# A change to a kernel

A Trainium2 kernel in raw Bass. Each change is traced through the code before it is run; then its result is given, and at the end why.

## The inputs

From the reference program:

~~~python
kernel_name = 'mk_adaln_d1_jaxref_r4_3e44fa'
_drawn_inputs = setup_inputs
def setup_inputs(seed: int=0):
    np.random.seed(seed)
    _w = jnp.asarray
    def _L0_attn_setup():
        import jax, jax.numpy as jnp
        import numpy as np
        DIM = 256
        HEADS = 16
        HEAD_DIM = DIM // HEADS
        ROPE_BASE = 500000.0
        SCALE = HEAD_DIM ** (-0.5)
        def _rope_cos_sin(T, dtype=jnp.float32):
            inv_freq = 1.0 / ROPE_BASE ** (jnp.arange(0, HEAD_DIM, 2, dtype=jnp.float32) / HEAD_DIM)
            t = jnp.arange(T, dtype=jnp.float32)
            freqs = t[:, None] * inv_freq[None, :]
            emb = jnp.concatenate([freqs, freqs], axis=-1)
            return (jnp.cos(emb).astype(dtype), jnp.sin(emb).astype(dtype))
        def _rotate_half(x):
            x1, x2 = jnp.split(x, 2, axis=-1)
            return jnp.concatenate([-x2, x1], axis=-1)
        def _apply_rope(x, cos, sin):
            return x * cos + _rotate_half(x) * sin
        key = jax.random.key(seed)
        k1, k2, k3 = jax.random.split(key, 3)
        B, T = (4, 1024)
        x = jax.random.normal(k1, (B, T, DIM), dtype=jnp.float32)
        W_qkv = jax.random.normal(k2, (DIM, 3 * DIM), dtype=jnp.float32) * DIM ** (-0.5)
        W_out = jax.random.normal(k3, (DIM, DIM), dtype=jnp.float32) * DIM ** (-0.5)
        return {'x': x, 'W_qkv': W_qkv, 'W_out': W_out}
    _L0_attn_in = _L0_attn_setup()
    def _L0_ffn_setup():
        import jax, jax.numpy as jnp
        import numpy as np
        E = 8
        K = 2
        CF = 1.25
        key = jax.random.key(seed)
        kx, kr, kg, ku, kd = jax.random.split(key, 5)
        D, F = (256, 1024)
        x = jax.random.normal(kx, (4, 512, D), dtype=jnp.float32)
        router_w = 0.02 * jax.random.normal(kr, (E, D), dtype=jnp.float32)
        wg = jax.random.normal(kg, (E, D, F), dtype=jnp.float32) / np.sqrt(D)
        wu = jax.random.normal(ku, (E, D, F), dtype=jnp.float32) / np.sqrt(D)
        wd = jax.random.normal(kd, (E, F, D), dtype=jnp.float32) / np.sqrt(F)
        return {'x': x, 'router_w': router_w, 'wg': wg, 'wu': wu, 'wd': wd}
    _L0_ffn_in = _L0_ffn_setup()
    _L0_c = _w((lambda *s: np.random.randn(*s).astype(np.float32) * 0.05)(2, 256))
    _L0_wmod = _w((lambda *s: np.random.randn(*s).astype(np.float32) * 0.05)(256, 6 * 256) * 256 ** (-0.5))
    _d = {'L0_attn_x': _L0_attn_in['x'], 'L0_attn_W_qkv': _L0_attn_in['W_qkv'], 'L0_attn_W_out': _L0_attn_in['W_out'], 'L0_ffn_router_w': _L0_ffn_in['router_w'], 'L0_ffn_wg': _L0_ffn_in['wg'], 'L0_ffn_wu': _L0_ffn_in['wu'], 'L0_ffn_wd': _L0_ffn_in['wd'], 'L0_c': _L0_c, 'L0_wmod': _L0_wmod}
    _x0 = _d['L0_attn_x']
    _d['L0_attn_x'] = jax.random.normal(jax.random.fold_in(jax.random.key(seed), 1), (2, 2048, 256), dtype=_x0.dtype)
    del _x0
    return _d
def setup_inputs(seed=0):
    import zlib
    import numpy as np
    out = dict(_drawn_inputs(seed))
    spreads = {}
    factors = {'L0_attn_W_qkv': 7.195, 'L0_attn_W_out': 6.558}
    for name, (base, spread) in spreads.items():
        noise = np.random.default_rng([zlib.crc32(name.encode()), seed]).standard_normal(out[name].shape)
        drawn = base * np.exp(spread * noise) if base else spread * noise
        out[name] = jnp.asarray(drawn.astype(out[name].dtype))
    for name, factor in factors.items():
        out[name] = (out[name] * factor).astype(out[name].dtype)
    return out
~~~

## The kernel

This version passes the check below. Parts that the changes do not touch are left out, as marked.

~~~python
from contextlib import ExitStack
import concourse.bass as bass
from concourse import mybir
P = 128
F32, F32R = mybir.dt.float32, mybir.dt.float32r
BF16, I32 = mybir.dt.bfloat16, mybir.dt.int32
ALU = mybir.AluOpType
ACT = mybir.ActivationFunctionType
AX = mybir.AxisListType.X
B, T, D = 2, 2048, 256
H, HD = 16, 16
HALF = HD // 2
N = B * T
NT = N // P
TB = NT // B
KC = D // P
HC = H // KC
E, TOPK, F = 8, 2, 1024
CAP = int(1.25 * N / E)
CT = CAP // P
XG = -(-CT // 2)
FC = F // P
HCAP = CAP // 2
WU = 5 * P + P
LAG = TB + 2
LN_EPS, DEN_EPS, TOPW_EPS, GATE_MIN = 1e-5, 1e-6, 1e-6, 0.25
TOP_BIT = 29
SEARCH = 6
NV = 5
XF = 4
FAR = 1 << 20
class Step:
    def __init__(self, k, j, rep):
        self.k, self.j, self.rep = k, j, rep
    def t(self, off):
        return self.k * 2 + (self.j + off)
    def par(self, off):
        return (self.j + off) % 2
    def half(self, off):
        return self.k + (self.j + off) // 2
def wait(eng, sem, value):
    if isinstance(value, int) and value <= 0:
        return
    assert isinstance(value, int) or bass.sinput_min_value(value) > 0
    eng.wait_ge(sem, value)
def wait_apart(eng, sem, value, apart):
    wait(eng, sem, value)
    eng.sem_inc(apart, 1)
def steps(eng, emit, segments):
    for lo, hi, looped in segments:
        if looped:
            with eng.Fori(lo // 2, hi // 2) as k:
                emit(Step(k, 0, lo))
                emit(Step(k, 1, lo + 1))
        else:
            for s in range(lo, hi):
                emit(Step(s // 2, s % 2, s))
ATT = [(-3, 4, False), (4, TB - 2, True), (TB - 2, TB + 8, False), (TB + 8, NT - 4, True),
       (NT - 4, NT + 6, False), (NT + 6, NT + TB, True), (NT + TB, NT + TB + 7, False)]
def alone(s):
    return s.rep >= NT + 6
def stages(s):
    r = s.rep
    u = r - LAG
    on = lambda t: 0 <= t < NT
    return dict(xload=on(r + 4), stats=on(r + 3), norm=on(r + 2), trh=on(r + 1), qkv=on(r), feat=on(r - 1), kv=on(r - 2),
                qload=on(u + 1), xrload=on(u), att=on(u), proj=on(u - 1), scale2=on(u - 2), second=on(u - 3),
                trh2=on(u - 4), logit=on(u - 5))
def build_program(nc, x, w_qkv, w_out, router, wg, wu, wd, c, wmod, rope, consts, out):
# ... lines 70 to 72 left out
    h2_rows = nc.dram_tensor("h2_rows", (N, D), F32, kind="Internal").ap()
    h2_t = h2_rows.rearrange("(n p) d -> n p d", p=P)
    q_store = nc.dram_tensor("q_store", (NT, P, D), F32, kind="Internal").ap()
    mod_store = nc.dram_tensor("mod_store", (B, 4, D), F32, kind="Internal").ap()
    with ExitStack() as ctx:
        def sb(name, shape, dt=F32):
            return ctx.enter_context(nc.sbuf_tensor(name, shape, dt))
        def sem(name):
            return ctx.enter_context(nc.semaphore(name))
        bank = [ctx.enter_context(nc.psum_tensor(f"bank{i}", [P, 512], F32)) for i in range(8)]
# ... lines 83 to 88 left out
        before = sb("before", [P, P], BF16)
        ones_b = sb("ones_b", [P, P], BF16)
        ones_f = sb("ones_f", [P, P])
        zeros = sb("zeros", [1, 512], BF16)
        rope_sb = sb("rope_sb", [P, TB, 3 * HALF])
        router_sb = sb("router_sb", [E, D])
        routerT = sb("routerT", [P, KC, E])
        c_sb = sb("c_sb", [B, D])
# ... lines 97 to 101 left out
        gate_sgn = sb("gate_sgn", [B, 2, D])
        mod_all = sb("mod_all", [P, B, 4, D])
        pad = sb("pad", [1, HALF])
        half_neg = sb("half_neg", [P, 1])
# ... lines 106 to 142 left out
        w_b = [sb(f"w_b{i}", [P, B, CT]) for i in range(2)]
        w_raw = sb("w_raw", [P, FC, WU])
        w_h, w_l = sb("w_h", [P, FC, WU], F32R), sb("w_l", [P, FC, WU], F32R)
        own = ExitStack()
        def sa(name, shape, dt=F32):
            return own.enter_context(nc.sbuf_tensor(name, shape, dt))
        wmod_sb = sa("wmod_sb", [P, KC, 6 * D])
        wqkv_sb = sa("wqkv_sb", [P, KC, 3 * D])
        wout_sb = sa("wout_sb", [P, KC, D])
        wout_g = [sa(f"wout_g{b}", [P, KC, D]) for b in range(B)]
        x_in = [sa(f"x_in{i}", [P, D]) for i in range(2)]
# ... lines 154 to 185 left out
        gw = sb("gw", [P, CT, D])
        xo, yo = sb("xo", [P, CT, D]), sb("yo", [P, CT, D])
        qk_ps = bank[0][:, :]
        v_ps = bank[1][:, 0:D]
        h2T_ps = bank[6][:, 0:D]
        o_ps = bank[2][:, 0:KC * (P + HC)].rearrange("p (c n) -> p c n", c=KC)
        lg_ps = [bank[6][:, D:D + E], bank[4][:, 0:E]]
        kv_ps = bank[3][:, 0:KC * (P + 1)].rearrange("p (c n) -> p c n", c=KC)
        hT_ps = bank[4][:, 0:D].rearrange("p (c n) -> p c n", c=KC)
        qT_ps = bank[5][:, 0:D]
        oT_ps = [bank[7][:, 0:D], bank[5][:, 0:D]]
        y_ps = bank[7][:, D:2 * D]
        row_ps = (bank[2][0:B, :], bank[7][0:B, :])
        ld_c, ld_mod, ld_const, ld_w = sem("ld_c"), sem("ld_mod"), sem("ld_const"), sem("ld_w")
        ld_rest, st_mod, ld_all = sem("ld_rest"), sem("st_mod"), sem("ld_all")
        ld_x, ld_q, ld_xr = ([sem(f"{n}{i}") for i in range(2)] for n in ("ld_x", "ld_q", "ld_xr"))
        st_q, st_x2, st_h2 = ([sem(f"{n}{i}") for i in range(2)] for n in ("st_q", "st_x2", "st_h2"))
        pe_pre, act_pre, dve_pre, pool_pre = sem("pe_pre"), sem("act_pre"), sem("dve_pre"), sem("pool_pre")
        link_s, plink_s = sem("link_s"), sem("plink_s")
        bn1, ag1, stat1, pow1, scale1, norm1 = (sem(n) for n in ("bn1", "ag1", "stat1", "pow1", "scale1", "norm1"))
        tr_h, hT_d, qk_done, qkv_done, neg_d = (sem(n) for n in ("tr_h", "hT_d", "qk_done", "qkv_done", "neg_d"))
        rope_m, rope_d, v_done, exp_d, feat_d = (sem(n) for n in ("rope_m", "rope_d", "v_done", "exp_d", "feat_d"))
        tr_q, qT_d, kv_d, kvb_d, kvb_link = (sem(n) for n in ("tr_q", "qT_d", "kv_d", "kvb_d", "kvb_link"))
        o_d, dmax, drec, att_d = sem("o_d"), sem("dmax"), sem("drec"), sem("att_d")
        tr_o, oT_d, y_d, x2_d = sem("tr_o"), sem("oT_d"), sem("y_d"), sem("x2_d")
        bn2, ag2, stat2, pow2, scale2 = (sem(n) for n in ("bn2", "ag2", "stat2", "pow2", "scale2"))
        norm2, pm2, h2_d = sem("norm2"), sem("pm2"), sem("h2_d")
        tr_h2, h2T_d, lg_d, lgc = sem("tr_h2"), sem("h2T_d"), sem("lg_d"), sem("lgc")
        iota_d = sem("iota_d")
# ... lines 215 to 218 left out
        facts_d, look_d, got_d, fin_l, idx_d = (sem(n) for n in ("facts_d", "look_d", "got_d", "fin_l", "idx_d"))
        raw_a, raw_b, sp_h, sp_l = sem("raw_a"), sem("raw_b"), sem("sp_h"), sem("sp_l")
        ga_d = [sem(f"ga_d{g}") for g in range(XG)]
        trx_d, xh_d, xl_d = sem("trx_d"), sem("xh_d"), sem("xl_d")
        gu_d, silu_d, hid_d, hh_d, hl_d, dn_d = (sem(n) for n in ("gu_d", "silu_d", "hid_d", "hh_d", "hl_d", "dn_d"))
        y_tile, wb_l, wb_d = sem("y_tile"), sem("wb_l"), sem("wb_d")
        gw0_d, gw_d, xo_d, ym_d, yo_d, sc_d = (sem(n) for n in ("gw0_d", "gw_d", "xo_d", "ym_d", "yo_d", "sc_d"))
        apart = sem("apart")
        block = ctx.enter_context(nc.Block())
        @block.sync
        def _(sp):
            sp.dma_start(c_sb[:, :], c).then_inc(ld_c, 16)
            sp.dma_start(const_sb[:, :], consts).then_inc(ld_c, 16)
            sp.dma_start(x_in[0][:, :], xt[0]).then_inc(ld_x[0], 16)
            sp.dma_start(x_in[1][:, :], xt[1]).then_inc(ld_x[1], 16)
            wm = wmod.rearrange("(c p) n -> p c n", p=P)
            sp.dma_start(wmod_sb[:, :, 0:2 * D], wm[:, :, 0:2 * D]).then_inc(ld_mod, 16)
            sp.dma_start(wqkv_sb[:, :, :], w_qkv.rearrange("(c p) n -> p c n", p=P)).then_inc(ld_w, 16)
            sp.dma_start(rope_sb[:, :, :], rope.rearrange("(n p) d -> p n d", p=P)).then_inc(ld_const, 16)
            sp.dma_start(wmod_sb[:, :, 2 * D:], wm[:, :, 2 * D:]).then_inc(ld_rest, 16)
            sp.dma_start(router_sb[:, :], router).then_inc(ld_rest, 16)
            sp.dma_start(wout_sb[:, :, :], w_out.rearrange("(c p) n -> p c n", p=P)).then_inc(ld_rest, 16)
            def load_weights(e, lo, done):
                hi = lo + FC // 2
                for k in range(KC):
                    for w, at in ((wg, 0), (wu, 2 * P)):
                        src = w[e, k * P:(k + 1) * P, :].rearrange("p (f n) -> p f n", n=P)
                        sp.dma_start(w_raw[:, lo:hi, at + k * P:at + (k + 1) * P], src[:, lo:hi, :]).then_inc(done, 16)
                sp.dma_start(w_raw[:, lo:hi, 4 * P:], wd[e].rearrange("(f p) n -> p f n", p=P)[:, lo:hi, :])\
                    .then_inc(done, 16)
            def step(s):
                on = stages(s)
                if on["qload"]:
                    o = 1 - LAG
                    wait(sp, o_d, s.t(o - 1))
                    wait(sp, st_q[s.par(o)], (s.half(o) + 1) * 16)
                    sp.dma_start(q_in[s.par(o)][:, :], q_store[s.t(o)]).then_inc(ld_q[s.par(o)], 16)
                if on["xrload"]:
                    o = -LAG
                    wait(sp, x2_d, s.t(o - 1))
                    sp.dma_start(x_re[s.par(o)][:, :], xt[s.t(o)]).then_inc(ld_xr[s.par(o)], 16)
                if on["second"]:
                    o = -LAG - 3
                    wait(sp, h2_d, s.t(o + 1))
                    sp.dma_start(h2_t[s.t(o)], h2[s.par(o)][:, :]).then_inc(st_h2[s.par(o)], 16)
                if on["xload"] and s.rep >= -2:
                    wait(sp, norm1, s.t(3))
                    sp.dma_start(x_in[s.par(4)][:, :], xt[s.t(4)]).then_inc(ld_x[s.par(4)], 16)
                if on["kv"]:
                    wait(sp, qT_d, s.t(-1))
                    sp.dma_start(q_store[s.t(-2)], qT[s.par(-2)][:, :]).then_inc(st_q[s.par(-2)], 16)
                if on["proj"]:
                    o = -LAG - 1
                    wait(sp, x2_d, s.t(o + 1))
                    sp.dma_start(out_t[s.t(o)], x2[s.par(o)][:, :]).then_inc(st_x2[s.par(o)], 16)
                if s.rep == 3:
                    sp.wait_ge(dve_pre, 5)
                    sp.dma_start(mod_store, mod_row[:, :, :]).then_inc(st_mod, 16)
                if s.rep == TB - 2:
                    sp.wait_ge(st_mod, 16)
                    sp.dma_start(mod_all[:, :, :, :].rearrange("p b r d -> p (b r d)"),
                                 mod_store.rearrange("b r d -> (b r d)").partition_broadcast(P)).then_inc(ld_all, 16)
                if s.rep == TB + 2:
                    load_weights(0, 0, raw_a)
                if s.rep == TB + 3:
                    load_weights(0, FC // 2, raw_b)
            steps(sp, step, ATT)
            sp.wait_ge(sp_h, 4)
            sp.wait_ge(sp_l, 4)
            load_weights(1, 0, raw_a)
            def expert(e, last):
                if last >= 1:
                    return
                wait(sp, sp_h, e * FC + FC)
                wait(sp, sp_l, e * FC + FC)
                load_weights(e + 1, FC // 2, raw_b)
                if last == 0:
                    wait(sp, sp_h, e * FC + FC + FC // 2)
                    wait(sp, sp_l, e * FC + FC + FC // 2)
                    load_weights(e + 2, 0, raw_a)
            with sp.Fori(0, (E - 2) // 2) as k:
                expert(k * 2, 0)
# ... lines 301 to 303 left out
        def _(pool):
# ... lines 305 to 326 left out
            def step(s):
                on = stages(s)
                if on["norm"]:
                    wait(pool, stat1, s.t(3))
                    wait(pool, norm1, s.t(2))
                    nc.gpsimd.tensor_tensor(rs1[:, :], ve1[s.par(2)][:, :], half_neg[:, :], ALU.pow).then_inc(pow1, 1)
                    pool.wait_ge(pow1, s.t(3))
                    nc.gpsimd.tensor_tensor(sh1[:, :], nm1[s.par(2)][:, :], rs1[:, :], ALU.mult).then_inc(scale1, 1)
                if on["scale2"]:
                    o = -LAG - 2
                    wait(pool, stat2, s.t(o + 1))
                    wait(pool, norm2, s.t(o))
                    nc.gpsimd.tensor_tensor(rs2[:, :], ve2[s.par(o)][:, :], half_neg[:, :], ALU.pow).then_inc(pow2, 1)
                    pool.wait_ge(pow2, s.t(o + 1))
                    nc.gpsimd.tensor_tensor(sh2[:, :], nm2[s.par(o)][:, :], rs2[:, :], ALU.mult).then_inc(scale2, 1)
                if on["second"]:
                    o = -LAG - 3
                    b = (s.rep + o) // TB
                    if s.rep + o == 0:
                        pool.wait_ge(ld_all, 16)
                    wait(pool, norm2, s.t(o + 1))
                    wait(pool, h2_d, s.t(o))
                    nc.gpsimd.tensor_tensor(xm2[:, :], xn2[s.par(o)][:, :], mod_all[:, b, 2, :], ALU.mult).then_inc(pm2, 1)
                    pool.wait_ge(pm2, s.t(o + 1))
                    wait(pool, st_h2[s.par(o)], s.half(o) * 16)
                    wait(pool, tr_h2, s.t(o - 1))
                    nc.gpsimd.tensor_tensor(h2[s.par(o)][:, :], xm2[:, :], mod_all[:, b, 1, :], ALU.add)\
                        .then_inc(h2_d, 1)
                if on["qkv"]:
                    wait(pool, rope_m, s.t(1))
                    wait(pool, feat_d, s.t(-1))
                    nc.gpsimd.tensor_tensor(rot[s.par(0)][:, :], rot_a[:, :], rot_b[:, :], ALU.add).then_inc(rope_d, 1)
            steps(pool, step, ATT)
            wT = lambda a: a.rearrange("p n e -> p e n")
            pool.wait_ge(r_dve, 1)
            nc.gpsimd.tensor_copy(w_hi[:, :, :], wgt[:, :, :]).then_inc(r_pool, 1)
            pool.wait_ge(r_pool, 1)
            nc.gpsimd.tensor_tensor(w_r1[:, :, :], wgt[:, :, :], w_hi[:, :, :], ALU.subtract).then_inc(r_pool, 1)
            pool.wait_ge(r_pool, 2)
            nc.gpsimd.tensor_copy(w_mid[:, :, :], w_r1[:, :, :]).then_inc(r_pool, 1)
            pool.wait_ge(r_pool, 3)
            nc.gpsimd.tensor_tensor(w_r2[:, :, :], w_r1[:, :, :], w_mid[:, :, :], ALU.subtract).then_inc(r_pool, 1)
            pool.wait_ge(r_pool, 4)
            nc.gpsimd.tensor_copy(vals[:, :, :, 2], wT(w_hi[:, :, :])).then_inc(r_pool, 1)
            nc.gpsimd.tensor_copy(vals[:, :, :, 3], wT(w_mid[:, :, :])).then_inc(r_pool, 1)
            nc.gpsimd.tensor_copy(vals[:, :, :, 4], wT(w_r2[:, :, :])).then_inc(r_pool, 1)
            def split_low(e, f, count):
                raw = raw_a if f < FC // 2 else raw_b
                wait(pool, raw, (e + 1) * 5 * 16)
                wait(pool, sp_h, count + 1)
                nc.gpsimd.tensor_tensor(w_l[:, f, :], w_raw[:, f, :], w_h[:, f, :].bitcast(F32), ALU.subtract)\
                    .then_inc(sp_l, 1)
            for f in range(FC - 2):
                split_low(0, f, f)
            def gather(rows, dst, idx, done):
                for a in range(CT):
                    nc.gpsimd.indirect_dma_start(
                        out=dst[:, a, :], out_offset=None, in_=rows,
                        in_offset=bass.IndirectOffsetOnAxis(ap=idx[:, a:a + 1], axis=0))\
                        .then_inc(done[a // 2] if isinstance(done, list) else done, 16)
            for i in range(2):
                pool.wait_ge(st_h2[i], NT // 2 * 16)
                pool.wait_ge(st_x2[i], NT // 2 * 16)
# ... lines 390 to 415 left out
        def _(act):
# ... lines 417 to 420 left out
            def step(s):
                on = stages(s)
                if on["trh"]:
                    b = (s.rep + 1) // TB
                    if s.rep == -1:
                        act.wait_ge(dve_pre, 3)
                    wait(act, tr_h, s.t(2))
                    wait(act, qkv_done, s.t(0))
                    for k in range(KC):
                        ins = nc.scalar.activation(hT[s.par(1)][:, k, :], hT_ps[:, k, :], ACT.Identity,
                                                   bias=mod_col[:, 0, k, b:b + 1], scale=mod_col[:, 1, k, b:b + 1])
                    ins.then_inc(hT_d, 1)
                if on["norm"]:
                    wait(act, scale1, s.t(3))
                    wait(act, tr_h, s.t(2))
                    nc.scalar.activation(hn[:, :], x_in[s.par(2)][:, :], ACT.Identity, bias=sh1[:, :],
                                         scale=rs1[:, :]).then_inc(norm1, 1)
                if on["feat"]:
                    wait(act, rope_d, s.t(0))
                    wait(act, feat_d, s.t(-1))
                    nc.scalar.activation(neg[:, :], rot[s.par(-1)][:, :], ACT.Relu, scale=-1.0).then_inc(neg_d, 1)
                if on["feat"]:
                    wait(act, neg_d, s.t(0))
                    nc.scalar.activation(ex[:, :], neg[:, :], ACT.Exp, scale=-1.0).then_inc(exp_d, 1)
                if on["proj"]:
                    o = -LAG - 1
                    wait(act, tr_o, s.t(o + 1))
                    wait(act, y_d, s.t(o))
                    nc.scalar.copy(attT[:, :], oT_ps[alone(s)]).then_inc(oT_d, 1)
                if on["qkv"]:
                    wait(act, qkv_done, s.t(1))
                    wait(act, kv_d, s.t(-1))
                    if s.rep < 2:
                        act.wait_ge(plink_s, 7)
                    nc.scalar.copy(vx[s.par(0)][:, :, 0:P], v_ps.rearrange("p (c n) -> p c n", c=KC)).then_inc(v_done, 1)
                if on["kv"]:
                    wait(act, tr_q, s.t(-1))
                    wait(act, st_q[s.par(-2)], s.half(-2) * 16)
                    nc.scalar.copy(qT[s.par(-2)][:, :], qT_ps).then_inc(qT_d, 1)
                if on["logit"]:
                    o = -LAG - 5
                    wait(act, lg_d, s.t(o + 1))
                    nc.scalar.copy(logits[:, s.t(o), :], lg_ps[alone(s)]).then_inc(lgc, 1)
                if on["scale2"]:
                    o = -LAG - 2
                    wait(act, scale2, s.t(o + 1))
                    wait(act, pm2, s.t(o - 1))
                    nc.scalar.activation(xn2[s.par(o)][:, :], x2[s.par(o)][:, :], ACT.Identity, bias=sh2[:, :], scale=rs2[:, :])\
                        .then_inc(norm2, 1)
                if on["trh2"]:
                    o = -LAG - 4
                    wait(act, tr_h2, s.t(o + 1))
                    wait(act, lg_d, s.t(o))
                    nc.scalar.copy(h2T[:, :], h2T_ps).then_inc(h2T_d, 1)
            steps(act, step, ATT)
            act.wait_ge(r_act, 1)
            nc.scalar.activation(big[1][:, :, :], big[0][:, :, :], ACT.Exp).then_inc(act_pre, 1)
            def split_high(e, f, count, implied=False):
                raw = raw_a if f < FC // 2 else raw_b
                wait(act, raw, (e + 1) * 5 * 16)
                if not implied:
                    wait(act, dn_d, count - FC + 1)
                nc.scalar.copy(w_h[:, f, :], w_raw[:, f, :]).then_inc(sp_h, 1)
            for f in range(FC - 2):
                split_high(0, f, f)
            def x_high(e, par, g, bk=7):
                n = min(2, CT - 2 * g) * P
                wait(act, trx_d, e * XG + g + 1)
                nc.scalar.copy(xT_h[par][:, :, 2 * g * P:2 * g * P + n],
                               bank[bk][:, 0:2 * n].rearrange("p (c n) -> p c n", c=KC)).then_inc(xh_d, 1)
            for g in range(XG):
                x_high(0, 0, g, bk=g)
            def expert(e, par, last):
                def gate_weight(a):
                    wait(act, wb_d, e + 1)
                    if a:
                        wait(act, gw_d, e * CT + a)
                    nc.scalar.activation(gw0[:, :], mod_all[:, 0, 3, :], ACT.Copy, scale=w_b[par][:, 0, a:a + 1])\
                        .then_inc(gw0_d, 1)
                for f in range(FC):
# ... lines 501 to 524 left out
        def _(dve):
            chain = [0]
            def link(ins):
                chain[0] += 1
                ins.then_inc(link_s, 1)
                dve.wait_ge(link_s, chain[0])
            V = nc.vector
# ... lines 532 to 538 left out
            def mod_rows():
                dve.wait_ge(pe_pre, 3)
                V.tensor_copy(routerT[:, :, :], bank[6][:, 0:KC * E].rearrange("p (c e) -> p c e", c=KC))
                V.tensor_copy(mod_row[:, 1, :], row_ps[0][:, D:])
                V.tensor_scalar(mod_row[:, 2, :], row_ps[1][:, 0:D], 1.0, None, ALU.add)
                for i, g in enumerate((row_ps[0][:, 0:D], row_ps[1][:, D:])):
                    V.tensor_scalar(gate_sgn[:, i, :], g, 0.0, 2.0, ALU.is_ge, ALU.mult)
                    link(V.tensor_scalar(gate_mag[:, i, :], g, -1.0, None, ALU.mult))
                    link(V.tensor_tensor(gate_mag[:, i, :], g, gate_mag[:, i, :], ALU.max))
                link(V.tensor_scalar(gate_mag[:, :, :], gate_mag[:, :, :], GATE_MIN, None, ALU.max))
                V.scalar_tensor_tensor(mod_row[:, 0:4:3, :], gate_sgn[:, :, :], -1.0, gate_mag[:, :, :],
                                       ALU.add, ALU.mult).then_inc(dve_pre, 1)
                V.tensor_copy(same_e[:, :], same_f)
            def gate_wout(b):
                dve.wait_ge(ld_all, 16)
                V.tensor_tensor(wout_g[b][:, :, :], wout_sb[:, :, :],
                                mod_all[:, b, 0, :].unsqueeze(1).to_broadcast([P, KC, D]), ALU.mult).then_inc(dve_pre, 1)
            def stats(src, st, mv, nm, ve, bn, ag, done, count):
                V.bn_stats(st[:, :], src).then_inc(bn, 1)
                wait_apart(dve, bn, count, apart)
                V.bn_aggr(mv[:, :], st[:, :]).then_inc(ag, 1)
                dve.wait_ge(ag, count)
                V.tensor_scalar(nm[:, :], mv[:, 0:1], -1.0, None, ALU.mult)
                V.tensor_scalar(ve[:, :], mv[:, 1:2], LN_EPS, None, ALU.add).then_inc(done, 1)
            def step(s):
                on = stages(s)
                if s.rep == -1:
                    dve.wait_ge(ld_w, 16)
                    V.tensor_scalar(wqkv_sb[:, :, 0:D], wqkv_sb[:, :, 0:D], float(HD) ** -0.5, None, ALU.mult)\
                        .then_inc(dve_pre, 1)
                if on["stats"]:
                    wait(dve, ld_x[s.par(3)], (s.half(3) + 1) * 16)
                    wait(dve, scale1, s.t(2))
                    stats(x_in[s.par(3)][:, :], st1, mv1, nm1[s.par(3)], ve1[s.par(3)], bn1, ag1, stat1, s.t(4))
                if s.rep in (TB, TB + 1):
                    gate_wout(s.rep - TB)
                if on["qkv"]:
                    if s.rep == 0:
                        dve.wait_ge(ld_const, 16)
                    cs = rope_sb[:, s.t(-(s.rep // TB) * TB), :]
                    wait(dve, qk_done, s.t(1))
                    wait(dve, rope_d, s.t(0))
                    g = 2 * D // HALF
                    V.tensor_tensor(rot_a[:, :].rearrange("p (g d) -> p g d", d=HALF),
                                    qk_ps.rearrange("p (g d) -> p g d", d=HALF),
                                    cs[:, 0:HALF].unsqueeze(1).to_broadcast([P, g, HALF]), ALU.mult)
                    qv = qk_ps.rearrange("p (g a d) -> p g a d", a=2, d=HALF)
                    rv = rot_b[:, :].rearrange("p (g a d) -> p g a d", a=2, d=HALF)
                    V.tensor_tensor(rv[:, :, 0, :], qv[:, :, 1, :],
                                    cs[:, 2 * HALF:].unsqueeze(1).to_broadcast([P, g // 2, HALF]), ALU.mult)
# ... lines 589 to 596 left out
                if on["att"]:
                    o = -LAG
                    wait(dve, o_d, s.t(o + 1))
                    V.tensor_scalar(den_m[:, :, :], o_ps[:, :, P:], DEN_EPS, None, ALU.max).then_inc(dmax, 1)
# ... lines 601 to 604 left out
                    V.tensor_tensor(att[:, :].rearrange("p (c h d) -> p c h d", c=KC, d=HD),
                                    o_ps[:, :, 0:P].rearrange("p c (h d) -> p c h d", d=HD),
                                    den_r[:, :, :].unsqueeze(3).to_broadcast([P, KC, HC, HD]), ALU.mult)\
                        .then_inc(att_d, 1)
                if on["proj"]:
                    o = -LAG - 1
                    wait(dve, y_d, s.t(o + 1))
                    wait(dve, ld_xr[s.par(o)], (s.half(o) + 1) * 16)
                    wait(dve, st_x2[s.par(o)], s.half(o) * 16)
                    wait(dve, norm2, s.t(o - 1))
                    V.tensor_tensor(x2[s.par(o)][:, :], y_ps, x_re[s.par(o)][:, :], ALU.add).then_inc(x2_d, 1)
                    dve.wait_ge(x2_d, s.t(o + 1))
                    wait(dve, scale2, s.t(o - 1))
                    stats(x2[s.par(o)][:, :], st2, mv2, nm2[s.par(o)], ve2[s.par(o)], bn2, ag2, stat2, s.t(o + 1))
                if s.rep == 2:
                    mod_rows()
                if s.rep in (TB + 1, NT + 1):
                    b = s.rep // TB - 1
                    dve.wait_ge(kv_d, s.rep - 1)
                    V.tensor_tensor(kvb[b][:, :, 0:P], kv_ps[:, :, 0:P],
                                    blk[:, 0:P].unsqueeze(1).to_broadcast([P, KC, P]), ALU.mult)
                    V.tensor_tensor(kvb[b][:, :, P:], kv_ps[:, :, P:P + 1].to_broadcast([P, KC, HC]),
                                    blk[:, P:].unsqueeze(1).to_broadcast([P, KC, HC]), ALU.mult).then_inc(kvb_d, 1)
            steps(dve, step, ATT)
            b8 = lambda a: a.unsqueeze(2).to_broadcast([P, NT, E])
            rev_b = rev[:, :].unsqueeze(1).to_broadcast([P, NT, E])
            X = [t[:, :, :] for t in big]
            Y = [t[:, :] for t in small]
            TT, RED = V.tensor_tensor, V.tensor_reduce
            for i in range(TOP_BIT + 2):
                V.memset(bits[:, i, :], 1 << (TOP_BIT - i) if i <= TOP_BIT else 0)
            dve.wait_ge(lgc, NT)
            dve.wait_ge(plink_s, 13)
# ... lines 638 to 715 left out
            def describe_tiles(e):
                sl = slot[:, e, :]
                TT(tile_ge[:, :, :], sl.unsqueeze(2).to_broadcast([P, NT, CT + 1]),
                   tile_thr[:, :].unsqueeze(1).to_broadcast([P, NT, CT + 1]), ALU.is_ge).then_inc(ge_d, 1)
                dve.wait_ge(ge_d, e + 1)
                RED(tile_no[:, :], tile_ge[:, :, 1:], AX, ALU.add).then_inc(tn_d, 1)
                TT(in_tile[:, :, :], tile_ge[:, :, 0:CT], tile_ge[:, :, 1:], ALU.subtract).then_inc(in_d, 1)
                dve.wait_ge(tn_d, e + 1)
                V.scalar_tensor_tensor(row_in[:, :], tile_no[:, :], -float(P), sl, ALU.mult, ALU.add).then_inc(ri_d, 1)
            def describe_facts(e, part):
                sl = slice(part * NT // 2, (part + 1) * NT // 2)
                if part == 0:
                    wait(dve, look_d, e)
                    dve.wait_ge(in_d, e + 1)
                TT(facts[:, sl, :, :], vals[:, e, sl, :].unsqueeze(3).to_broadcast([P, NT // 2, NV, CT]),
                   in_tile[:, sl, :].unsqueeze(2).to_broadcast([P, NT // 2, NV, CT]), ALU.mult)
            def describe_rows(e, part):
                if part == 0:
                    dve.wait_ge(ri_d, e + 1)
                sl = slice(part * P // 4, (part + 1) * P // 4)
                TT(onehot[:, sl, :], iota_b[:, sl, :], row_in[:, :].unsqueeze(1).to_broadcast([P, P // 4, NT]),
                   ALU.is_equal).then_inc(facts_d, 1)
            def describe(e):
                describe_tiles(e)
                for part in range(2):
                    describe_facts(e, part)
                for part in range(4):
                    describe_rows(e, part)
            def chained(sem, base):
                n = [0]
                def lk(ins):
                    n[0] += 1
                    ins.then_inc(sem, 1)
                    dve.wait_ge(sem, base + n[0])
                return lk
# ... lines 751 to 763 left out
            def find_weights(e, par):
                lk = chained(wb_l, e * 3)
                lk(TT(w_slot[:, 0, :], got[:, 2, :], got[:, 3, :], ALU.add))
                V.tensor_scalar(w_slot[:, 2, :], got[:, 1, :], float(TB) + 0.5, None, ALU.is_ge)
                lk(TT(w_slot[:, 1, :], w_slot[:, 0, :], got[:, 4, :], ALU.add))
                lk(TT(w_b[par][:, 1, :], w_slot[:, 2, :], w_slot[:, 1, :], ALU.mult))
                TT(w_b[par][:, 0, :], w_slot[:, 1, :], w_b[par][:, 1, :], ALU.subtract).then_inc(wb_d, 1)
# ... lines 771 to 775 left out
            def x_low(e, par, g, bk=7):
                n = min(2, CT - 2 * g) * P
                wait(dve, xh_d, e * XG + g + 1)
                sl = slice(2 * g * P, 2 * g * P + n)
                V.tensor_tensor(xT_l[par][:, :, sl], bank[bk][:, 0:2 * n].rearrange("p (c n) -> p c n", c=KC),
                                xT_h[par][:, :, sl].bitcast(F32), ALU.subtract).then_inc(xl_d, 1)
            for g in range(XG):
                x_low(0, 0, g, bk=g)
            def weigh(e):
                wait(dve, sc_d, e * CT * 16 + 16)
                for a in range(CT):
                    if a == CT - 1:
                        wait(dve, dn_d, (e + 1) * FC)
                    elif a % 2 == 0:
                        wait(dve, y_tile, e * (CT // 2) + a // 2 + 1)
                    V.tensor_tensor(yo[:, a, :], bank[4 + a // 2][:, a % 2 * D:(a % 2 + 1) * D], gw[:, a, :], ALU.mult)\
                        .then_inc(ym_d, 1)
            def combine(e, lo, hi):
                wait(dve, xo_d, (e + 1) * CT * 16)
                for a in range(lo, hi):
                    wait(dve, ym_d, e * CT + a + 2)
                    V.tensor_tensor(yo[:, a, :], yo[:, a, :], xo[:, a, :], ALU.add).then_inc(yo_d, 1)
            def expert(e, par, first=False, last=False, ahead=True):
                if not first:
                    weigh(e - 1)
                for f in range(FC):
# ... lines 802 to 816 left out
                    if f < CT:
                        wait(dve, gw0_d, e * CT + f + 1)
                        V.scalar_tensor_tensor(gw[:, f, :], mod_all[:, 1, 3, :], w_b[par][:, 1, f:f + 1], gw0[:, :],
                                               ALU.mult, ALU.add).then_inc(gw_d, 1)
                    if f == 1 and not last:
# ... lines 822 to 842 left out
        def _(pe):
            MM = nc.tensor.matmul
            TR = nc.tensor.transpose
            pe.wait_ge(act_pre, 1)
            for k in range(KC):
                last = TR(bank[0][:, k * B:(k + 1) * B], c_act[:, k * P:(k + 1) * P], ident[0:B, 0:B])
            last.then_inc(pe_pre, 1)
            pe.wait_ge(dve_pre, 1)
            pe.wait_ge(ld_mod, 16)
            for i in range(2):
                for m in range(KC):
                    for k in range(KC):
                        at = i * D + m * P
                        last = MM(bank[1][:, (i * KC + m) * B:(i * KC + m + 1) * B], wmod_sb[:, k, at:at + P],
                                  cT[:, k, :], start=k == 0, stop=k == KC - 1)
            last.then_inc(pe_pre, 1)
            def mod_rows():
                pe.wait_ge(ld_rest, 48)
                for i in range(2):
                    for k in range(KC):
                        at = 2 * D + i * 2 * D
                        MM(row_ps[i], cT[:, k, :], wmod_sb[:, k, at:at + 2 * D], start=k == 0, stop=k == KC - 1)
                for k in range(KC):
                    last = TR(bank[6][:, k * E:(k + 1) * E], router_sb[:, k * P:(k + 1) * P], ident[0:E, 0:E])
                last.then_inc(pe_pre, 1)
            def step(s):
                on = stages(s)
                if on["trh"]:
                    wait(pe, norm1, s.t(2))
                    wait(pe, hT_d, s.t(1))
                    for k in range(KC):
                        last = TR(hT_ps[:, k, :], hn[:, k * P:(k + 1) * P], ident[:, :])
# ... lines 875 to 887 left out
                if on["kv"]:
                    wait(pe, feat_d, s.t(-1))
                    wait(pe, qT_d, s.t(-2))
                    for k in range(KC):
                        last = TR(qT_ps[:, k * P:(k + 1) * P], feat[:, k * P:(k + 1) * P], ident[:, :])
                    last.then_inc(tr_q, 1)
                    wait(pe, v_done, s.t(-1))
                    if (s.rep - 2) % TB == 0:
                        if s.rep == 2:
                            pe.wait_ge(plink_s, 4)
                        else:
                            pe.wait_ge(kvb_d, 1)
                        MM(bank[3][:, :], zeros[0:1, 0:P], zeros[0:1, :], start=True, stop=False, skip_group_check=True)
                    for k in range(KC):
                        last = MM(kv_ps[:, k, :], feat[:, D + k * P:D + (k + 1) * P], vx[s.par(-2)][:, k, :],
                                  start=False, stop=False, skip_group_check=True)
                    last.then_inc(kv_d, 1)
                if s.rep == 1:
                    mod_rows()
                if on["proj"]:
                    o = -LAG - 1
                    wait(pe, att_d, s.t(o + 1))
                    if alone(s):
                        wait(pe, oT_d, s.t(o))
                    else:
                        wait(pe, x2_d, s.t(o))
                    for k in range(KC):
                        last = TR(oT_ps[alone(s)][:, k * P:(k + 1) * P], att[:, k * P:(k + 1) * P], ident[:, :])
                    last.then_inc(tr_o, 1)
                if on["att"]:
                    o = -LAG
                    b = (s.rep + o) // TB
                    if s.rep == LAG:
                        pe.wait_ge(dve_pre, 5)
                    if s.rep in (LAG, NT + 2):
                        pe.wait_ge(kvb_d, b + 1)
                    wait(pe, ld_q[s.par(o)], (s.half(o) + 1) * 16)
# ... lines 925 to 929 left out
                if on["logit"]:
                    o = -LAG - 5
                    wait(pe, h2T_d, s.t(o + 1))
                    if alone(s):
# ... lines 934 to 937 left out
                if on["proj"]:
                    o = -LAG - 1
                    b = (s.rep + o) // TB
                    wait(pe, oT_d, s.t(o + 1))
                    if s.rep == LAG + 1:
                        pe.wait_ge(dve_pre, 7)
                    if alone(s):
# ... lines 945 to 948 left out
                if on["trh2"]:
                    o = -LAG - 4
                    if s.rep + o == 0:
                        pe.wait_ge(dve_pre, 5)
                    wait(pe, h2_d, s.t(o + 1))
                    wait(pe, h2T_d, s.t(o))
                    if on["logit"] and s.rep <= NT + 6:
                        wait(pe, lgc, s.t(o if not alone(s) else o - 1))
                    for k in range(KC):
                        last = TR(h2T_ps[:, k * P:(k + 1) * P], h2[s.par(o)][:, k * P:(k + 1) * P], ident[:, :])
# ... lines 959 to 975 left out
            def look(e):
                wait(pe, facts_d, e * 4 + 4)
                for n in range(NT):
                    last = MM(bank[7][:, 0:NV * CT], onehot[:, :, n], facts[:, n, :, :].rearrange("p v a -> p (v a)"),
                              start=n == 0, stop=n == NT - 1)
                last.then_inc(look_d, 1)
            def transpose_x(e, g, first=False):
                tiles = range(2 * g, min(2 * g + 2, CT))
                wait(pe, ga_d[g], (e + 1) * len(tiles) * 16)
                if not first:
                    wait(pe, xl_d, e * XG + g)
                    wait(pe, got_d, e + 1)
                for k in range(KC):
                    for j, a in enumerate(tiles):
                        at = (k * len(tiles) + j) * P
                        last = TR(bank[g if first else 7][:, at:at + P], xg[:, a, k * P:(k + 1) * P], ident[:, :])
                last.then_inc(trx_d, 1)
            PASSES = ((0, 0), (0, 1), (1, 0))
# ... lines 994 to 998 left out
            def expert(e, par, last_e):
                W, XT = (w_h, w_l), (xT_h[par], xT_l[par])
                def gate_up(f):
# ... lines 1002 to 1004 left out
                    for h in range(2):
# ... lines 1006 to 1008 left out
                        for m in range(2):
                            n = 0
                            for k in range(KC):
                                for i, j in PASSES:
                                    at = (2 * m + k) * P
                                    last = MM(bank[2 * h + m][:, 0:HCAP], W[i][:, f, at:at + P], XT[j][:, k, cols],
                                              start=n == 0, stop=n == 3 * KC - 1)
                                    n += 1
# ... lines 1017 to 1046 left out
def kernel(L0_attn_x, L0_attn_W_qkv, L0_attn_W_out, L0_ffn_router_w, L0_ffn_wg, L0_ffn_wu, L0_ffn_wd, L0_c, L0_wmod):
# ... lines 1048 to 1053 left out
    rope = np.concatenate([np.cos(ang), np.sin(ang), -np.sin(ang)], axis=1).astype(np.float32)
    row = np.arange(P)
    consts = np.concatenate([
        row[:, None] == row[None, :],
        row[:, None] // HD == row[None, :] // HD,
        row[:, None] // HD == np.arange(HC)[None, :],
        row[:, None] == np.arange(E)[None, :],
        row[:, None] % E == row[None, :] % E,
    ], axis=1).astype(np.float32)
    arrays = {
        "x": L0_attn_x, "w_qkv": L0_attn_W_qkv, "w_out": L0_attn_W_out, "router": L0_ffn_router_w, "wg": L0_ffn_wg,
        "wu": L0_ffn_wu, "wd": L0_ffn_wd, "c": L0_c, "wmod": L0_wmod, "rope": rope, "consts": consts,
    }
    arrays = {n: np.ascontiguousarray(a) for n, a in arrays.items()}
    aps = {n: nc.dram_tensor(n, a.shape, mybir.dt.from_np(a.dtype), kind="ExternalInput").ap()
           for n, a in arrays.items()}
    out = nc.dram_tensor("out", (B, T, D), F32, kind="ExternalOutput").ap()
# ... lines 1071 to 1074 left out
~~~

## The check

Each version is built for the chip and then run in the instruction-level simulator with its race detector on. The run must end, and the outputs must be finite and agree with the reference within bounds. A version can fail by a data race, a semaphore race, a deadlock, NaN or inf, wrong values, a read of memory that it has not written, or a refusal by the build. The simulator fills memory that was never written with NaN and refuses most reads of bytes that still belong to an earlier tile.

## Change 1, to the kernel above

~~~diff
--- before.py
+++ after.py
@@ -21,6 +21,7 @@
 XG = -(-CT // 2)
 FC = F // P
 HCAP = CAP // 2
+WEIGHT_LOADS = 2 * KC + 1
 WU = 5 * P + P
 LAG = TB + 2
 LN_EPS, DEN_EPS, TOPW_EPS, GATE_MIN = 1e-5, 1e-6, 1e-6, 0.25
@@ -197,7 +198,7 @@
         y_ps = bank[7][:, D:2 * D]
         row_ps = (bank[2][0:B, :], bank[7][0:B, :])
         ld_c, ld_mod, ld_const, ld_w = sem("ld_c"), sem("ld_mod"), sem("ld_const"), sem("ld_w")
-        ld_rest, st_mod, ld_all = sem("ld_rest"), sem("st_mod"), sem("ld_all")
+        ld_rest, st_mod, ld_ga, ld_all = sem("ld_rest"), sem("st_mod"), sem("ld_ga"), sem("ld_all")
         ld_x, ld_q, ld_xr = ([sem(f"{n}{i}") for i in range(2)] for n in ("ld_x", "ld_q", "ld_xr"))
         st_q, st_x2, st_h2 = ([sem(f"{n}{i}") for i in range(2)] for n in ("st_q", "st_x2", "st_h2"))
         pe_pre, act_pre, dve_pre, pool_pre = sem("pe_pre"), sem("act_pre"), sem("dve_pre"), sem("pool_pre")
@@ -235,17 +236,17 @@
             sp.dma_start(wmod_sb[:, :, 0:2 * D], wm[:, :, 0:2 * D]).then_inc(ld_mod, 16)
             sp.dma_start(wqkv_sb[:, :, :], w_qkv.rearrange("(c p) n -> p c n", p=P)).then_inc(ld_w, 16)
             sp.dma_start(rope_sb[:, :, :], rope.rearrange("(n p) d -> p n d", p=P)).then_inc(ld_const, 16)
-            sp.dma_start(wmod_sb[:, :, 2 * D:], wm[:, :, 2 * D:]).then_inc(ld_rest, 16)
-            sp.dma_start(router_sb[:, :], router).then_inc(ld_rest, 16)
-            sp.dma_start(wout_sb[:, :, :], w_out.rearrange("(c p) n -> p c n", p=P)).then_inc(ld_rest, 16)
-            def load_weights(e, lo, done):
+            def load_weights(e, lo, done, parts=range(WEIGHT_LOADS)):
                 hi = lo + FC // 2
-                for k in range(KC):
-                    for w, at in ((wg, 0), (wu, 2 * P)):
-                        src = w[e, k * P:(k + 1) * P, :].rearrange("p (f n) -> p f n", n=P)
-                        sp.dma_start(w_raw[:, lo:hi, at + k * P:at + (k + 1) * P], src[:, lo:hi, :]).then_inc(done, 16)
-                sp.dma_start(w_raw[:, lo:hi, 4 * P:], wd[e].rearrange("(f p) n -> p f n", p=P)[:, lo:hi, :])\
-                    .then_inc(done, 16)
+                for part in parts:
+                    if part < 2 * KC:
+                        w, at, k = (wg, wu)[part // KC], (0, 2 * P)[part // KC], part % KC
+                        src = w[e, k * P:(k + 1) * P, :].rearrange("p (f n) -> p f n", n=P)[:, lo:hi, :]
+                        dst = w_raw[:, lo:hi, at + k * P:at + (k + 1) * P]
+                    else:
+                        src = wd[e].rearrange("(f p) n -> p f n", p=P)[:, lo:hi, :]
+                        dst = w_raw[:, lo:hi, 4 * P:]
+                    sp.dma_start(dst, src).then_inc(done, 16)
             def step(s):
                 on = stages(s)
                 if on["qload"]:
@@ -271,17 +272,26 @@
                     o = -LAG - 1
                     wait(sp, x2_d, s.t(o + 1))
                     sp.dma_start(out_t[s.t(o)], x2[s.par(o)][:, :]).then_inc(st_x2[s.par(o)], 16)
-                if s.rep == 3:
+                if s.rep in (-1, 0):
+                    at = (s.rep + 1) * 2 * D + 2 * D
+                    sp.dma_start(wmod_sb[:, :, at:at + 2 * D], wm[:, :, at:at + 2 * D]).then_inc(ld_rest, 16)
+                if s.rep == 1:
+                    sp.dma_start(router_sb[:, :], router).then_inc(ld_rest, 16)
+                    sp.dma_start(wout_sb[:, :, :], w_out.rearrange("(c p) n -> p c n", p=P)).then_inc(ld_rest, 16)
+                if s.rep == TB - 2:
                     sp.wait_ge(dve_pre, 5)
                     sp.dma_start(mod_store, mod_row[:, :, :]).then_inc(st_mod, 16)
-                if s.rep == TB - 2:
-                    sp.wait_ge(st_mod, 16)
-                    sp.dma_start(mod_all[:, :, :, :].rearrange("p b r d -> p (b r d)"),
-                                 mod_store.rearrange("b r d -> (b r d)").partition_broadcast(P)).then_inc(ld_all, 16)
-                if s.rep == TB + 2:
-                    load_weights(0, 0, raw_a)
-                if s.rep == TB + 3:
-                    load_weights(0, FC // 2, raw_b)
+                if 0 <= s.rep - (TB - 1) < 4:
+                    row = s.rep - (TB - 1)
+                    if row == 0:
+                        sp.wait_ge(st_mod, 16)
+                    for b in range(B):
+                        sp.dma_start(mod_all[:, b, row, :], mod_store[b, row, :].partition_broadcast(P))\
+                            .then_inc(ld_all if row else ld_ga, 16)
+                if 0 <= s.rep - (LAG + 1) < WEIGHT_LOADS:
+                    part = s.rep - (LAG + 1)
+                    load_weights(0, 0, raw_a, parts=(part,))
+                    load_weights(0, FC // 2, raw_b, parts=(part,))
             steps(sp, step, ATT)
             sp.wait_ge(sp_h, 4)
             sp.wait_ge(sp_l, 4)
@@ -343,7 +353,7 @@
                     o = -LAG - 3
                     b = (s.rep + o) // TB
                     if s.rep + o == 0:
-                        pool.wait_ge(ld_all, 16)
+                        pool.wait_ge(ld_all, 3 * B * 16)
                     wait(pool, norm2, s.t(o + 1))
                     wait(pool, h2_d, s.t(o))
                     nc.gpsimd.tensor_tensor(xm2[:, :], xn2[s.par(o)][:, :], mod_all[:, b, 2, :], ALU.mult).then_inc(pm2, 1)
@@ -372,7 +382,7 @@
             nc.gpsimd.tensor_copy(vals[:, :, :, 4], wT(w_r2[:, :, :])).then_inc(r_pool, 1)
             def split_low(e, f, count):
                 raw = raw_a if f < FC // 2 else raw_b
-                wait(pool, raw, (e + 1) * 5 * 16)
+                wait(pool, raw, (e + 1) * WEIGHT_LOADS * 16)
                 wait(pool, sp_h, count + 1)
                 nc.gpsimd.tensor_tensor(w_l[:, f, :], w_raw[:, f, :], w_h[:, f, :].bitcast(F32), ALU.subtract)\
                     .then_inc(sp_l, 1)
@@ -477,7 +487,7 @@
             nc.scalar.activation(big[1][:, :, :], big[0][:, :, :], ACT.Exp).then_inc(act_pre, 1)
             def split_high(e, f, count, implied=False):
                 raw = raw_a if f < FC // 2 else raw_b
-                wait(act, raw, (e + 1) * 5 * 16)
+                wait(act, raw, (e + 1) * WEIGHT_LOADS * 16)
                 if not implied:
                     wait(act, dn_d, count - FC + 1)
                 nc.scalar.copy(w_h[:, f, :], w_raw[:, f, :]).then_inc(sp_h, 1)
@@ -550,7 +560,7 @@
                                        ALU.add, ALU.mult).then_inc(dve_pre, 1)
                 V.tensor_copy(same_e[:, :], same_f)
             def gate_wout(b):
-                dve.wait_ge(ld_all, 16)
+                dve.wait_ge(ld_ga, B * 16)
                 V.tensor_tensor(wout_g[b][:, :, :], wout_sb[:, :, :],
                                 mod_all[:, b, 0, :].unsqueeze(1).to_broadcast([P, KC, D]), ALU.mult).then_inc(dve_pre, 1)
             def stats(src, st, mv, nm, ve, bn, ag, done, count):
@@ -570,8 +580,8 @@
                     wait(dve, ld_x[s.par(3)], (s.half(3) + 1) * 16)
                     wait(dve, scale1, s.t(2))
                     stats(x_in[s.par(3)][:, :], st1, mv1, nm1[s.par(3)], ve1[s.par(3)], bn1, ag1, stat1, s.t(4))
-                if s.rep in (TB, TB + 1):
-                    gate_wout(s.rep - TB)
+                if s.rep in (TB + 1, TB + 2):
+                    gate_wout(s.rep - TB - 1)
                 if on["qkv"]:
                     if s.rep == 0:
                         dve.wait_ge(ld_const, 16)
@@ -616,7 +626,7 @@
                     dve.wait_ge(x2_d, s.t(o + 1))
                     wait(dve, scale2, s.t(o - 1))
                     stats(x2[s.par(o)][:, :], st2, mv2, nm2[s.par(o)], ve2[s.par(o)], bn2, ag2, stat2, s.t(o + 1))
-                if s.rep == 2:
+                if s.rep == 3:
                     mod_rows()
                 if s.rep in (TB + 1, NT + 1):
                     b = s.rep // TB - 1
@@ -857,7 +867,7 @@
                                   cT[:, k, :], start=k == 0, stop=k == KC - 1)
             last.then_inc(pe_pre, 1)
             def mod_rows():
-                pe.wait_ge(ld_rest, 48)
+                pe.wait_ge(ld_rest, 64)
                 for i in range(2):
                     for k in range(KC):
                         at = 2 * D + i * 2 * D
@@ -902,7 +912,7 @@
                         last = MM(kv_ps[:, k, :], feat[:, D + k * P:D + (k + 1) * P], vx[s.par(-2)][:, k, :],
                                   start=False, stop=False, skip_group_check=True)
                     last.then_inc(kv_d, 1)
-                if s.rep == 1:
+                if s.rep == 3:
                     mod_rows()
                 if on["proj"]:
                     o = -LAG - 1
~~~

### Trace

1. The diff, hunk by hunk.
 - WEIGHT_LOADS = 2*KC+1 = 5.
 - New semaphore ld_ga.
 - SP prologue: three ld_rest loads removed. load_weights is rewritten with `parts`, writing w_raw on raw_a/raw_b.
 - SP step: wmod_sb halves at reps -1 and 0, router_sb and wout_sb at rep 1. mod_store write moves from rep 3 to 14. mod_all is loaded by row at reps 15..18 on ld_ga/ld_all. Expert 0 weights load at reps 19..23.
 - Pool: ld_all wait becomes 96.
 - split_low, split_high: wait uses WEIGHT_LOADS.
 - DVE gate_wout: waits ld_ga 32, and moves to reps 17, 18. DVE mod_rows moves from rep 2 to 3.
 - PE mod_rows: waits ld_rest 64, and moves from rep 1 to 3.

2. Constants: N=4096, NT=32, TB=16, LAG=18, FC=8, KC=2. ATT is -3..3 unrolled, 4..13 looped (reps 4, 5 only), 14..23 unrolled, 24..27 looped, 28..37 unrolled, 38..47 looped, 48..54 unrolled. Does any new `s.rep` test fall inside a loop, where it would be skipped or repeated? The tests name -1, 0, 1, 3, 14, 15..18, 17, 18 and 19..23. All sit in unrolled ranges, with 23 the last trip before the loop at 24. Each fires once.

3. load_weights. Parts 0,1 give wg with k=0,1 at columns 0 and 128. Parts 2,3 give wu at 256 and 384. Part 4 gives wd at 512..767, width 256 = D. The old version covered the same regions in another order. Sources keep [lo:hi]. Default parts produce 5 increments of 16 for later experts; for expert 0, reps 19..23 produce 80 on raw_a and 80 on raw_b. `wait(act, raw, (e + 1) * WEIGHT_LOADS * 16)` asks 80 for e=0, the full total. Could expert 1's DMAs fill that count early? SP waits `sp_h, 4` and `sp_l, 4` before `load_weights(1, 0, raw_a)`, and those splits waited for all 80. The count cannot mix. w_raw is its own sb allocation, and the later load time only shortens its use.

4. ld_rest. At rep -1, at = 512, slice 512:1024. At rep 0, at = 1024, slice 1024:1536, the end of 6*D. With router and wout the total is 4*16 = 64. `pe.wait_ge(ld_rest, 64)` takes the full sum, so all four have landed. PE reads wmod_sb 512..1023 and 1024..1535 in mod_rows, after that wait. The prologue matmuls read only at+P up to 512, under ld_mod.

5. Does moving these loads into the step make a cycle? SP at rep 1 first waits `norm1, s.t(3)` = 4, tile 3's normalisation, issued by ACT at rep 1. That depends on DVE statistics issued at rep 0 and PE transposes up to tile 1, none of which needs ld_rest. PE first needs ld_rest at rep 3. Before it in that step PE needs norm1 5 and hT_d 4 (ACT rep 2), feat_d 2 (DVE rep 2), qT_d 1 (ACT rep 2), and v_done 2. The qkv waits are left out, but that stage's printed partners concern tile 3 and earlier. DVE reaches its own mod_rows at the end of step 3 and there waits pe_pre 3. Nothing in the printed part of PE step 3 before mod_rows needs DVE work later than that point. No cycle is shown.

6. Banks for mod_rows at rep 3. Writes go to row_ps in banks 2 and 7 and to bank 6. Around rep 3 PE uses banks 0, 1, 3, 4, 5; bank 2 starts with att at rep 18, bank 7 with proj at 19, bank 6 with trh2 at 22. Could PE overwrite bank 2 while DVE still reads? `if s.rep == LAG: pe.wait_ge(dve_pre, 5)` follows the DVE read chain. The transposes at 19 come after that wait in PE order, and trh2 repeats it at rep 22. The bank and quadrant collision rule of the Trainium skill on PSUM is respected, since DVE reads only after pe_pre 3.

7. dve_pre. ACT asks 3 at rep -1, the wqkv scaling at DVE rep -1 is one increment, mod_rows gives the next, and two gate_wout calls complete 7. The prologue increments are partly left out, but the relative order wqkv scaling, mod_rows, gate_wout(0), gate_wout(1) is unchanged. Hence 5 still means mod_rows finished, and 7 still means both wout_g. The chained `link` helper numbers itself in emission order, so moving mod_rows one step does not disturb its counts.

8. mod_store. SP at rep 14 waits dve_pre 5, reached by DVE at rep 3, then writes. At rep 15 row 0 waits st_mod 16 before reading DRAM. Rows 1..3 follow on the same sequencer after that wait. Each source is D elements broadcast to [P, D], into `mod_all[:, b, row, :]`, also [P, D]; the partition dimension is dim 0. The eight slices cover mod_all exactly.

9. ld_ga and ld_all. Row 0 for two b gives 32 = B*16. Rows 1..3 give 6*16 = 96 = 3*B*16. Both waits are full totals. Does gate_wout read a row being loaded? It reads only row 0; rows 1..3 are disjoint bytes. Its wout_sb has landed by ld_rest 64, known to DVE through pe_pre 3.

10. Pool reads rows 1 and 2 at rep 21 (`s.rep + o == 0`, o = -21), after waiting 96. SP issues the last pair at rep 18. Among SP's waits up to there, qload at 17 and 18 has o_d values of at most 0 and is skipped; st_q concerns tiles 0 and 1, stored at reps 2 and 3; norm1 asks at most 21 and qT_d at most 17. SP reaches step 18 without h2_d, and the Pool work behind norm1 and qT_d is issued by Pool's rep 18, before its wait at rep 21, so no loop with Pool.

11. DVE lost its direct ld_all wait: who orders its read of row 3, `mod_all[:, 1, 3, :]`, in the expert part? DVE waits lgc NT. ACT's logits copies follow lg_d, PE's logits follow h2T_d and tr_h2, PE's transpose follows `wait(pe, h2_d, ...)`, and Pool's h2 follows the 96. The chain closes, and ACT's gate_weight read inherits it through tr_h2.

12. gate_wout one step later. DVE calls run at reps 17 and 18; PE asks 7 at rep 19, `if s.rep == LAG + 1`. In step 17 gate_wout precedes kvb, which waits kv_d 16, produced by PE at rep 17 without any wout_g. In step 18 gate_wout(1) precedes att and waits only ld_ga. The first y_d, and so x2_d 1, comes after 7; SP waits x2_d 1 at rep 19, after it has issued every mod_all load. No cycle.

13. Weighing: no fault was found. The riskiest new access is DVE and ACT reading mod_all row 3, whose load is ordered through Pool's `pool.wait_ge(ld_all, 3 * B * 16)` and h2_d onward; that line closes it. The remainder of the doubt lies in left-out prologue and qkv waits. The forecast is a pass.

Verdict before the run: it passes the check (chance of passing: 94 in 100).

### Result

The version passed the check.

## Why change 1 passed

A near version failed with a semaphore race:

~~~text
SemaphoreRace: SP (I-147) increments semaphore 106:ld_all from 64 to 80 and is not ordered after DVE (I-3332)'s wait for it >= 64, which can be met by SP (I-139) (incremented it to 48), SP (I-140) (incremented it to 64) and also by SP (I-140) (incremented it to 64) and this update: on hardware the wait may pass after either.
~~~

From that version to this one:

~~~diff
--- before.py
+++ after.py
@@ -199,5 +199,5 @@
         row_ps = (bank[2][0:B, :], bank[7][0:B, :])
         ld_c, ld_mod, ld_const, ld_w = sem("ld_c"), sem("ld_mod"), sem("ld_const"), sem("ld_w")
-        ld_rest, st_mod, ld_all = sem("ld_rest"), sem("st_mod"), sem("ld_all")
+        ld_rest, st_mod, ld_ga, ld_all = sem("ld_rest"), sem("st_mod"), sem("ld_ga"), sem("ld_all")
         ld_x, ld_q, ld_xr = ([sem(f"{n}{i}") for i in range(2)] for n in ("ld_x", "ld_q", "ld_xr"))
         st_q, st_x2, st_h2 = ([sem(f"{n}{i}") for i in range(2)] for n in ("st_q", "st_x2", "st_h2"))
@@ -288,5 +288,5 @@
                     for b in range(B):
                         sp.dma_start(mod_all[:, b, row, :], mod_store[b, row, :].partition_broadcast(P))\
-                            .then_inc(ld_all, 16)
+                            .then_inc(ld_all if row else ld_ga, 16)
                 if 0 <= s.rep - (LAG + 1) < WEIGHT_LOADS:
                     part = s.rep - (LAG + 1)
@@ -354,5 +354,5 @@
                     b = (s.rep + o) // TB
                     if s.rep + o == 0:
-                        pool.wait_ge(ld_all, 4 * B * 16)
+                        pool.wait_ge(ld_all, 3 * B * 16)
                     wait(pool, norm2, s.t(o + 1))
                     wait(pool, h2_d, s.t(o))
@@ -561,5 +561,5 @@
                 V.tensor_copy(same_e[:, :], same_f)
             def gate_wout(b):
-                dve.wait_ge(ld_all, 2 * B * 16)
+                dve.wait_ge(ld_ga, B * 16)
                 V.tensor_tensor(wout_g[b][:, :, :], wout_sb[:, :, :],
                                 mod_all[:, b, 0, :].unsqueeze(1).to_broadcast([P, KC, D]), ALU.mult).then_inc(dve_pre, 1)
~~~

The riskiest place is DVE's early wait in `gate_wout`, which needs only row 0 of `mod_all` while SP goes on loading rows 1 to 3. Row 0's two DMAs increment `ld_ga`, and `dve.wait_ge(ld_ga, B * 16)` asks 32, everything that semaphore ever receives. Rows 1 to 3 increment `ld_all` six times by 16, and Pool's `pool.wait_ge(ld_all, 3 * B * 16)` asks 96, again the whole total. No later DMA can help meet either wait.

In the near version all eight DMAs incremented `ld_all`, and DVE waited for `2 * B * 16`, 64 of 128. The message shows it: SP (I-147) raises the count from 64 to 80 and is not ordered after DVE (I-3332)'s wait for 64. By the values, I-147 is likely the first row 2 load.

The rule comes from the message and from the Trainium skill's DMA page: with several DMAs in flight on one semaphore, early engine completions of a later DMA can fill the count before an earlier one has fully landed. On a chip the wait could then pass before row 1 has fully landed, though `gate_wout` reads only row 0 (not run). Pool's near wait, `4 * B * 16`, was a full total and is not blamed.

The trace in hindsight. The forecast was right. Step 9 decided it: both waits are full totals, 32 and 96. Step 13 ranks row 3's reads as riskiest; the near run points to the partial wait that step 9 excludes.

Step 5 is false at "PE transposes up to tile 1": ACT at rep 1 waits `tr_h, s.t(2)`, which is 3, so tiles 0 to 2. PE issues the third at its own rep 1, still before `mod_rows` at rep 3, so the conclusion holds.

Step 3 closes early reloading for `raw_a` only; for `raw_b` the printed `wait(sp, sp_h, e * FC + FC)` and `wait(sp, sp_l, e * FC + FC)` close it. Steps 5 and 7 rest partly on left-out qkv and prologue lines; the pass settles those doubts for the simulator only.

To carry over. When one DMA load is split into several on a shared semaphore and a consumer waits for only the first pieces, check that every increment its wait does not count is ordered after the wait or after the increments it counts; otherwise give those pieces a semaphore of their own.
